# A change to a kernel

A Trainium2 kernel in raw Bass for eight cores. Each change is traced through the code before it is run; then its result is given, and at the end why.

## The inputs

From the reference program:

~~~python
kernel_name = 'mk_decoder_preln_d1_seqx_r4_022de9'
~~~

The reference program's inputs, by name, type and shape, before any split over the cores:

~~~text
x: float32 [4, 512, 1024]
ctx_4096: float32 [4, 64, 1024]
mask_SxS2_bk0: bool [512, 64]
L0_attn_ln_w: float32 [1024]
L0_attn_ln_b: float32 [1024]
L0_attn_Wq: float32 [1024, 1024]
L0_attn_Wk: float32 [256, 1024]
L0_attn_Wv: float32 [256, 1024]
L0_attn_Wo: float32 [1024, 1024]
L0_xattn_w_q: float32 [1024, 1024]
L0_xattn_w_k: float32 [256, 1024]
L0_xattn_w_v: float32 [256, 1024]
L0_xattn_w_out: float32 [1024, 1024]
L0_ffn_route_w: float32 [8, 1024]
L0_ffn_A: float32 [8, 16, 1024]
L0_ffn_Bw: float32 [8, 1024, 16]
~~~

## The kernel

This version passes the check below. Parts that the changes do not touch are left out, as marked.

~~~python
from contextlib import ExitStack
import concourse.bass as bass
from concourse import mybir
F32 = mybir.dt.float32
F16 = mybir.dt.float16
BF16 = mybir.dt.bfloat16
I32 = mybir.dt.int32
U8 = mybir.dt.uint8
ACT = mybir.ActivationFunctionType
ALU = mybir.AluOpType
AX = mybir.AxisListType
CORES = 8
P = 128
B, S, D = 4, 512, 1024
HALVES = CORES // B
SQ = S // HALVES
C = 64
H, G, DH = 32, 8, 32
R = H // G
E, LR = 8, 16
NT = S // P
QT = SQ // P
KC = D // P
KV = G * DH
# ... lines 25 to 32 left out
PAIRS = R // 2
HP = H // 2
PER_G = PAIRS * NT
STEPS = HP * NT
LATE = KC * D // 2
class Chain:
    def __init__(self, eng, sem):
        self.eng, self.sem, self.n = eng, sem, 0
    def link(self, ins):
        self.n += 1
        ins.then_inc(self.sem, 1)
        self.eng.wait_ge(self.sem, self.n)
# ... lines 45 to 49 left out
def rsqrt(eng, ch, out, v, tmp, iters=3):
# ... lines 51 to 67 left out
def norm_factors(dve, ch, norm, t):
    own = slice(t, t + 1)
    v, r = norm["va"][:, own], norm["rs"][:, own]
    tmp = norm["tmp"][:, own]
    ch.link(dve.tensor_scalar(v, norm["mv"][:, t, 1:2], EPS, None, ALU.add))
# ... lines 73 to 77 left out
    ch.link(dve.tensor_scalar(v, norm["mv"][:, t, 0:1], -1.0, None, ALU.mult))
    return dve.tensor_tensor(v, v, r, ALU.mult)
def normalise(act, z, norm, xt, t):
    return act.activation(z[:, t, :], xt[:, t, :], ACT.Identity, scale=norm["rs"][:, t:t + 1], bias=norm["va"][:, t:t + 1])
def ring_wait(eng, sem, use, ring):
    if use >= ring:
# ... lines 84 to 94 stand in the diff
    ch.link(dve.tensor_scalar(mean, total, 1.0 / size, None, ALU.mult))
    ch.link(dve.tensor_scalar(steps, pos, mean, None, ALU.mult))
    ch.link(dve.tensor_scalar(steps.bitcast(I32), steps.bitcast(I32), EXPONENT, None, ALU.bitwise_and))
    return dve.tensor_scalar(steps, steps, 1.5, None, ALU.mult)
def round_row(eng, row, step):
    return eng.tensor_scalar(row, row, step, step, ALU.add, ALU.subtract)
# ... lines 101 to 103 left out
def rows_of_wo(keep):
    places = [keep["Wo"]] + keep["late"]
    rows = [p[:].bitcast(F32).rearrange("p (j n) -> p j n", n=D) for p in places]
    return [r[:, j, :] for r in rows for j in range(r.shape[1])]
def project(nc, a, keep):
    ctx = ExitStack()
    with ctx:
        def sb(name, shape, dt):
            return ctx.enter_context(nc.sbuf_tensor("p_" + name, shape, dt))
        def sem(name):
            return ctx.enter_context(nc.semaphore("p_" + name))
        xt, wm, wr, cst, headsK, headsQ, Vs, id16 = (keep[n] for n in ("xt", "wm", "wr", "cst", "headsK", "headsQ", "Vs", "id16"))
        id32, wsum_o, pos_o = keep["id32"], keep["wsum_o"], keep["pos_o"]
        nat_o = rows_of_wo(keep)
        raw_k = sb("raw_k", [P, KC, KV], F32)
        raw_v = sb("raw_v", [P, KC, KV], F32)
# ... lines 120 to 126 stand in the diff
        ones = keep["ones"]
        magic = sb("magic", [P, 1], F32)
        junk = sb("junk", [P, 2, D], BF16)
        wsum = sb("wsum", [P, 2], F32)
        wpart = sb("wpart", [P, KC // 2], F32)
# ... lines 132 to 147 stand in the diff
        sq = sb("sq", [P, NT], F32)
# ... lines 149 to 151 left out
        psA = ctx.enter_context(nc.psum_tensor("p_psA", [P, 4, S], F32))
        psT = [ctx.enter_context(nc.psum_tensor(f"p_psT{i}", [P, S], F32)) for i in range(2)]
        psX = ctx.enter_context(nc.psum_tensor("p_psX", [P, S], F32))
        psW = ctx.enter_context(nc.psum_tensor("p_psW", [P, 5], F32))
        lnw_rows = psA[:, 0:2].rearrange("p a n -> p (a n)")
        lnb_rows = psA[:, 2:4].rearrange("p a n -> p (a n)")
        psQ = [psT[0][:], psT[1][:], psX[:], psA[:, 0]]
        GUESS_K, TOTAL_V, TOTAL_K, TOTAL_Q, GUESS_O = range(5)
        x_in = [sem(f"x_in{t}") for t in range(NT)]
        ident_in, ln_in, angles_in, pos_k_in, pos_o_in = sem("ident_in"), sem("ln_in"), sem("angles_in"), sem("pos_k_in"), sem("pos_o_in")
# ... lines 162 to 168 stand in the diff
        q_full = sem("q_full")
        guessed_k, guessed_o, nat_k_round = sem("guessed_k"), sem("guessed_o"), sem("nat_k_round")
        summed_k, summed_v, summed_q = sem("summed_k"), sem("summed_v"), sem("summed_q")
        totalled, total_read = sem("totalled"), sem("total_read")
# ... lines 173 to 176 left out
        limited = [sem(f"limited{n}") for n in range(3)]
        limited_act, limited_dve = sem("limited_act"), sem("limited_dve")
        cos_k, turned_k, k_hi, k_lo = sem("cos_k"), sem("turned_k"), sem("k_hi"), sem("k_lo")
# ... lines 180 to 191 stand in the diff
        def unit_in(u):
            n, kp = divmod(u, KP)
# ... lines 194 to 199 left out
        def own_heads(i):
# ... lines 201 to 207 stand in the diff
            return own[:, :, DH:2 * DH], turn_c[:, buf, at].rearrange("p (h d) -> p h d", d=DH), own[:, :, 0:DH]
# ... lines 209 to 216 stand in the diff
            sp.dma_start(raw_v[:], a["wvT"].rearrange("p (k n) -> p k n", k=KC)).then_inc(raw_v_in, 16)
            sp.dma_start(raw_k[:], a["wkT"].rearrange("p (k n) -> p k n", k=KC)).then_inc(raw_k_in, 16)
            for k in range(KC):
                sp.dma_start(raw_q[:, k, :], a["wqT"][:, k * D:(k + 1) * D]).then_inc(raw_q_in[k], 16)
            nat = a["wo_nat"].rearrange("(p j) n -> p j n", p=P)
            for j in range(ROWS_O):
                sp.dma_start(nat_o[j], nat[:, j, :]).then_inc(nat_o_in[j], 16)
        @block.tensor
        def _(pe):
            def total(use, chunks):
                if use == TOTAL_V:
                    pe.wait_ge(total_read, 1)
                elif use >= TOTAL_K:
                    pe.wait_ge(scaled[(WV, WK, WQ)[use - TOTAL_K]], 1)
                for i, src in enumerate(chunks):
                    mm = pe.matmul(psW[:, use:use + 1], ones[:], src, start=(i == 0), stop=(i == len(chunks) - 1))
                mm.then_inc(totalled, 1)
            def transpose_act(t):
                pe.wait_ge(q_magic, t + 1)
                for n in range(2):
                    ring_wait(pe, t_free, 2 * t + n, 2)
                    for j in range(KP):
# ... lines 239 to 271 stand in the diff
                    pe.wait_ge(limited_act, LIMITED_ON_ACT.index(u) + 1)
                elif u in LIMITED_ON_DVE:
                    pe.wait_ge(limited_dve, LIMITED_ON_DVE.index(u) + 1)
                else:
# ... lines 276 to 291 stand in the diff
                for n in range(2):
                    act.wait_ge(t_full, 2 * t + n + 1)
                    act.activation(aT[:, KP * n:KP * n + KP, t * P:(t + 1) * P], psT[n][:].rearrange("p (k q) -> p k q", k=KP),
                                   ACT.Copy, bias=-MAGIC).then_inc(t_free, 1)
# ... lines 296 to 298 left out
            def limit_unit(u):
                act.wait_ge(clipped[WQ], u + 1)
                act.activation(unit_out(u), unit_in(u), ACT.Copy, bias=-MAGIC).then_inc(limited_act, 1)
            def values_high(t):
                act.wait_ge(kv_full, t + 1)
                act.activation(Vs[:, t, :, 0:DH], psA[:, t, KV:2 * KV].rearrange("p (g d) -> p g d", g=G), ACT.Copy,
                               scale=sx[:, t:t + 1]).then_inc(v_hi, 1)
# ... lines 306 to 310 left out
            def queries_high(i):
# ... lines 312 to 315 left out
                buf, at = turn_half(i)
# ... lines 317 to 321 left out
            def sum_wq(i):
                for k in (2 * i, 2 * i + 1):
                    act.wait_ge(raw_q_in[k], 16)
                if i >= 1:
                    act.wait_ge(summed_q, i)
# ... lines 327 to 338 stand in the diff
            add_pair(raw_v[:], wsum[:, 0:1]).then_inc(summed_v, 1)
# ... lines 340 to 368 stand in the diff
                pool.wait_ge(tok_scale, t // 2 + 1)
                pool.tensor_scalar(y[t], y[t], sq[:, t:t + 1], MAGIC, ALU.mult, ALU.add).then_inc(q_magic, 1)
            def divide(n, w):
                pool.wait_ge(scaled[n], 1)
                pool.tensor_scalar(w, w, wr[:, n:n + 1], MAGIC, ALU.mult, ALU.add).then_inc(rounded[n], 1)
# ... lines 374 to 379 left out
            def limit_unit(u):
                pool.wait_ge(clipped[WQ], u + 1)
                pool.tensor_scalar(unit_out(u), unit_in(u), 1.0, -MAGIC, ALU.mult, ALU.add).then_inc(limited[WQ], 1)
            def turn_keys(t):
                pool.wait_ge(cos_k, t + 1)
                own = slice(t * KV, (t + 1) * KV)
                pool.tensor_tensor(turn_c[:, 0, own], turn_c[:, 0, own], turn_s[:, 0, own], ALU.add).then_inc(turned_k, 1)
            def keys_low():
                pool.wait_ge(k_hi, 1)
                k_ = headsK.rearrange("p t g c -> p (t g) c")
                pool.tensor_tensor(k_[:, :, 2 * DH:], turn_c[:, 0].rearrange("p (h d) -> p h d", d=DH), k_[:, :, 0:DH],
                                   ALU.subtract).then_inc(k_lo, 1)
# ... lines 392 to 398 stand in the diff
                pool.tensor_tensor(lower, whole, upper, ALU.subtract)
            pool.wait_ge(raw_v_in, 16)
            divide(WV, raw_v[:])
# ... lines 402 to 406 left out
            limit(WK, raw_k[:], Wt[:, :, 0:KV])
            to_integers(2)
            to_integers(3)
# ... lines 410 to 422 stand in the diff
            for i in range(HALF_TURNS):
# ... lines 424 to 430 left out
        def _(dve):
# ... lines 432 to 435 left out
            dve.wait_ge(ident_in, 16)
            ch.link(dve.tensor_copy(id16[:], id32[:]))
            def stats(t):
                dve.wait_ge(x_in[t], 16)
                tile_stats(dve, ch, mv[:, t, :], bn[:, t, :], xt[:, t, :], held[:, 0:1])
# ... lines 441 to 447 stand in the diff
                for _ in range(3):
# ... lines 449 to 458 left out
            def largest(t):
                add_bias(t)
                ins = dve.tensor_reduce(am[:, t:t + 1], y[t], AX.X, ALU.max, apply_absolute_value=True)
                if t % 2 == 1:
                    ch.link(ins)
# ... lines 464 to 468 left out
            def scale_of(n, use, size):
                dve.wait_ge(totalled, use + 1)
                ch.link(dve.tensor_scalar(wm[:, n:n + 1], psW[:, use:use + 1], 1.0 / size, EPS, ALU.mult, ALU.max))
                dve.reciprocal(wr[:, n:n + 1], wm[:, n:n + 1]).then_inc(scaled[n], 1)
            def clip(n, w):
                return dve.tensor_scalar(w, w, MAGIC + 1, MAGIC - 1, ALU.min, ALU.max).then_inc(clipped[n], 1)
            def clip_unit(u):
# ... lines 476 to 480 left out
                if u in LIMITED_ON_DVE:
                    dve.wait_ge(clipped[WQ], u + 1)
                    dve.tensor_scalar(unit_out(u), unit_in(u), MAGIC, None, ALU.subtract).then_inc(limited_dve, 1)
# ... lines 484 to 490 stand in the diff
            def turn_keys(t):
                dve.wait_ge(v_hi, t + 1)
                turn(psA[:, t, 0:KV], KV, sx_k[:, t:t + 1], t, 0, t * KV).then_inc(cos_k, 1)
                dve.scalar_tensor_tensor(Vs[:, t, :, DH + 1:], psA[:, t, KV:2 * KV].rearrange("p (g d) -> p g d", g=G),
                                         sx[:, t:t + 1], Vs[:, t, :, 0:DH], ALU.mult, ALU.subtract).then_inc(kv_free, 1)
            stats(0)
# ... lines 497 to 505 stand in the diff
            dve.wait_ge(total_read, GUESS_K + 1)
            ch.link(dve.tensor_scalar(step_k[:], pos_k[:], guess[:], None, ALU.mult))
            ch.link(dve.tensor_scalar(step_k[:].bitcast(I32), step_k[:].bitcast(I32), EXPONENT, None, ALU.bitwise_and))
# ... lines 509 to 526 stand in the diff
            ch.link(dve.tensor_scalar(sx_k[:], sx[:], wm[:, WK:WK + 1], 1.0 / SHRINK, ALU.mult, ALU.mult))
            dve.wait_ge(angles_in, 32)
            scale_of(WQ, TOTAL_Q, D * D)
            dve.wait_ge(scaled[WQ], 1)
# ... lines 531 to 551 stand in the diff
                    lower, whole, upper = query_parts(i)
                    dve.tensor_tensor(lower, whole, upper, ALU.subtract)
EARLY = PER_G + 6
# ... lines 555 to 557 left out
def rows_at(step):
    def before(step):
        return min(FIRST + 2 * step, EARLY + step, STEPS)
# ... lines 561 to 567 stand in the diff
NE = E * LR
# ... lines 569 to 575 stand in the diff
def dve_chunks(h):
    return 2 if h % 2 == 1 and h < HP * KC // (2 * KC - 2) or h in (HP - 4, HP - 3, HP - 1) else 1
def attend(nc, a, keep, parts):
    ctx = ExitStack()
    with ctx:
        def sb(name, shape, dt):
            return ctx.enter_context(nc.sbuf_tensor("a_" + name, shape, dt))
        def pb(name, shape, dt=F32):
            return ctx.enter_context(nc.psum_tensor("a_" + name, shape, dt))
        def sem(name):
            return ctx.enter_context(nc.semaphore("a_" + name))
        xt, Wo, wr, cst, headsK, headsQ, Vs, id16 = (keep[n] for n in ("xt", "Wo", "wr", "cst", "headsK", "headsQ", "Vs", "id16"))
        kB, vB, ctx_kv = keep["kB"], keep["vB"], keep["ctx_kv"]
        whole, z, norm, mb = (keep[n] for n in ("whole", "z", "norm", "mb"))
        wm, wsum_o, nat_o, nat_o_in = keep["wm"], keep["wsum_o"], rows_of_wo(keep), keep["nat_o_in"]
        step_o = keep["step_o"]
        junk = sb("junk", [P, 2, D], BF16)
# ... lines 593 to 597 left out
        st = sb("st", [P, ST_RING, 1 + PAIRS, S], F16)
# ... lines 599 to 601 left out
        nm = sb("nm", [P, 2, NT, PAIRS], F16)
# ... lines 603 to 612 left out
        psT = pb("psT", [P, 2 * S], F16)
        psM = [pb(f"psM{i}", [P, S]) for i in range(2)]
# ... lines 615 to 621 stand in the diff
        raw_in = [sem(f"raw_in{i}") for i in range(RAW_RING)]
        scaled, clipped, split_hi = sem("scaled"), sem("clipped"), sem("split_hi")
        done = [sem(f"done{i}") for i in range(RAW_RING)]
        wo_total, nat_o_round, summed_o, wo_scaled = (sem(n) for n in ("wo_total", "nat_o_round", "summed_o", "wo_scaled"))
        ctx_in, whole_in, ctx_full = sem("ctx_in"), sem("whole_in"), sem("ctx_full")
        t_full, t_free = sem("t_full"), sem("t_free")
# ... lines 628 to 634 stand in the diff
        o_scale, o_magic, o_int = sem("o_scale"), sem("o_magic"), sem("o_int")
# ... lines 636 to 642 stand in the diff
        t_order += [("out", t) for t in range(QT)]
        assert len(t_order) == T_USES
        t_place = {use: i for i, use in enumerate(t_order)}
# ... lines 646 to 688 left out
        def _(pe):
            def t_bank(*use):
                ring_wait(pe, t_free, t_place[use], 1)
                return psT
            def stack(g, n):
                bank = t_bank("stack", g, n)
# ... lines 695 to 697 left out
                for i in range(2):
                    for t in range(QT):
                        at = (S if n == 0 else 0) + i * SQ + t * P
                        mm = pe.transpose(bank[0:96, at:at + P], headsQ[:, t, R * g + 2 * n + i, :], id16[:])
                mm.then_inc(t_full, 1)
            def rows(w):
                g, pr, t = w // PER_G, w // NT % PAIRS, w % NT
                pe.wait_ge(t_free, t_place["stack", g, pr] + 1)
                bank, ring = bank_of(w)
                ring_wait(pe, m_free, w, ring)
                pe.matmul(bank[:], st[0:96, g % ST_RING, 1 + pr, t * P:(t + 1) * P], st[0:96, g % ST_RING, 0, :],
                          start=True, stop=True).then_inc(m_full, 1)
# ... lines 710 to 732 stand in the diff
                pe.matmul(psS[step % 2][:], st[0:97, g % ST_RING, 0, c * P:(c + 1) * P], st[0:97, g % ST_RING, 1 + pr, :],
                          start=True, stop=True).then_inc(s_full, 1)
            def weigh(h, t):
# ... lines 736 to 741 left out
                bank = O[h % 2]
# ... lines 743 to 748 left out
            def project_context(step):
# ... lines 750 to 754 left out
                for i, k in (divmod(n, KC) for n in share):
                    if i < 2:
                        mm = pe.matmul(psC[:, i * C:(i + 1) * C], wk[:, k, i * P:(i + 1) * P], cf[:, k, 0, :], start=(k == 0), stop=(k == KC - 1))
                    else:
                        mm = pe.matmul(psC[:, 2 * C:2 * C + KV], cf[:, k].rearrange("p a c -> p (a c)"), wv[:, k, :],
                                       start=(k == 0), stop=(k == KC - 1))
# ... lines 761 to 772 stand in the diff
            for step in range(STEPS):
                g, i = divmod(step, PER_G)
# ... lines 775 to 781 left out
                if i == MAX_AT and g + 1 < G:
                    max_rows(g + 1)
                if i in STACK_AT and g + 3 < G:
                    stack(g + 3, STACK_AT[i])
# ... lines 786 to 792 stand in the diff
                if CTX_AT <= step < CTX_AT + CTX_STEPS:
                    project_context(step)
# ... lines 795 to 801 stand in the diff
                for k in range(KC):
                    mm = pe.transpose(bank[:, k * P:(k + 1) * P], qi[:, t, k * P:(k + 1) * P], id16[:])
                mm.then_inc(t_full, 1)
            transpose_out(0)
            for t in range(QT):
                pe.wait_ge(t_free, t_place["out", t] + 1)
                for n in range(2):
                    use = STEPS + 2 * t + n
                    ring_wait(pe, m_free, use, 2)
                    for k in range(KC):
                        mm = pe.matmul(psM[use % 2][:], oT[:, t, k, :], Wo[:, k * D + n * S:k * D + (n + 1) * S], start=(k == 0), stop=(k == KC - 1))
# ... lines 813 to 819 stand in the diff
                act.wait_ge(t_full, t_place["stack", g, n] + 1)
                first, num = ((0, 2), (2, 1))[n]
                act.activation(st[0:96, g % ST_RING, first:first + num, :].rearrange("p a q -> p (a q)"), psT[0:96, 0:num * S],
# ... lines 823 to 834 stand in the diff
                    act.wait_ge(pv_done, h - 2)
                act.wait_ge(s_full, step + 1)
                act.activation(pt[:, h % 3, c, :], psS[step % 2][:], ACT.Exp).then_inc(s_free, 1)
            def split_high(i):
                n, at, cols = pieces[i]
# ... lines 840 to 848 stand in the diff
                wait_piece(act, i)
                if i == rounds[0]:
                    act.wait_ge(wo_scaled, 1)
                act.activation(w, w, ACT.Identity, scale=wr[:, WO:WO + 1], bias=magic[:]).then_inc(scaled, 1)
# ... lines 853 to 863 stand in the diff
                if step > 0:
                    exps(step)
                if step < 2:
                    lay_stack(2, step)
                if i == MAX_AT and g + 1 < G:
# ... lines 869 to 876 stand in the diff
                    else:
                        scale_piece(i)
            act.wait_ge(o_scale, 1)
            act.activation(y[:, 1, :], att[:, 1, :], ACT.Identity, scale=osq[:, 1:2], bias=magic[:]).then_inc(o_magic, 1)
            for t in range(QT):
                act.wait_ge(t_full, t_place["out", t] + 1)
# ... lines 883 to 910 left out
        def _(dve):
# ... lines 912 to 929 left out
            def split_low(i):
                n, at, cols = pieces[i]
                dve.wait_ge(split_hi, splits.index(i) + 1)
                dve.scalar_tensor_tensor(parts[n][1][:, at:at + cols], raw[:, i % RAW_RING, 0:cols], UP, parts[n][0][:, at:at + cols],
                                         ALU.mult, ALU.subtract).then_inc(done[i % RAW_RING], 1)
            def clip_piece(i):
                w = raw[:, i % RAW_RING, :]
                dve.wait_ge(scaled, rounds.index(i) + 1)
                dve.tensor_scalar(w, w, MAGIC + 1, MAGIC - 1, ALU.min, ALU.max).then_inc(clipped, 1)
# ... lines 939 to 946 stand in the diff
                maxima(w)
            dve.wait_ge(mask_in, 16)
            dve.tensor_scalar(mb[:], mk[:], -MASKED, MASKED, ALU.mult, ALU.add)
            for step in range(STEPS):
# ... lines 951 to 954 left out
                if h >= 1 and c < dve_chunks(h - 1):
# ... lines 956 to 963 stand in the diff
                    dve.tensor_scalar(cst[:, 3:4], wm[:, WO:WO + 1], 1.0 / QB, None, ALU.mult)
# ... lines 965 to 1001 left out
            ch.link(dve.tensor_scalar(va, norm["mv"][:, :, 1], EPS, None, ALU.add))
            rsqrt(dve, ch, rs, va, norm["tmp"][:])
            ch.link(dve.tensor_scalar(va, norm["mv"][:, :, 0], -1.0, None, ALU.mult))
# ... lines 1005 to 1009 left out
NH = 2 * R
# ... lines 1011 to 1014 left out
def finish(nc, a, keep, parts, out):
    ctx = ExitStack()
    with ctx:
        def sb(name, shape, dt):
            return ctx.enter_context(nc.sbuf_tensor("b_" + name, shape, dt))
        def pb(name, shape, dt=F32):
            return ctx.enter_context(nc.psum_tensor("b_" + name, shape, dt))
        def sem(name):
            return ctx.enter_context(nc.semaphore("b_" + name))
# ... lines 1024 to 1046 left out
        xt = keep["xt"]
# ... lines 1048 to 1066 left out
        psX = [pb(f"psX{i}", [P, S]) for i in range(2)]
        psQ = [pb(f"psQ{i}", [P, S]) for i in range(2)]
        psW = [pb(f"psW{i}", [P, S]) for i in range(2)]
        psC = pb("psC", [P, NH, C])
        psV = pb("psV", [P, S])
        O = psV[:, 0:4 * 2 * (DH + 1)].rearrange("p (a h c) -> p a h c", a=4, h=2)
        fixed = sem("fixed")
# ... lines 1074 to 1115 left out
        def _(pe):
# ... lines 1117 to 1153 left out
            def scores(u):
                t, gp = divmod(u, GP)
                if t == 0:
                    pe.wait_ge(q_free, gp + 1)
                if u == 0:
                    pe.wait_ge(fixed, 1)
                    pe.wait_ge(ctx_lo, 1)
                ring_wait(pe, c_free, u, 1)
                pe.matmul(psC[:], idb[:], bc(mb[:, t, :], 1, NH), start=True, stop=False)
                for i in range(2):
                    g = 2 * gp + i
                    q = [p[:, g, t * P:(t + 1) * P] for p in qT]
                    mm = products(psC[:, R * i:R * i + R, :], three(q, [p[:, g] for p in kB]), first=False, last=(i == 1))
                mm.then_inc(c_full, 1)
# ... lines 1168 to 1202 left out
            def expert_rows(t):
                pe.wait_ge(x_free, x_place["ln3", t, 1] + 1)
                bank = q_bank(q_exp(t))
# ... lines 1206 to 1209 left out
            def transpose_wh(t):
                pe.wait_ge(wh_ready, t + 1)
                bank = x_bank("wh", t, 0)
                pe.transpose(bank[:, 0:P], wh[:, t].rearrange("p e r -> p (e r)"), idf[:]).then_inc(x_full, 1)
            def expert_out(t, n):
                pe.wait_ge(x_free, x_place["wh", t, 0] + 1)
# ... lines 1216 to 1222 stand in the diff
            for gp in range(2):
# ... lines 1224 to 1332 left out
            def stats(t):
                tile_stats(dve, ch, norm["mv"][:, t, :], norm["bn"][:, t, :], xt[:, t, :], held[:])
# ... lines 1335 to 1421 left out
def build(nc, a, out):
    ctx = ExitStack()
    with ctx:
        def sb(name, shape, dt):
            return ctx.enter_context(nc.sbuf_tensor(name, shape, dt))
# ... lines 1427 to 1429 left out
        keep = {
            "xt": sb("xt", [P, NT, D], F32),
# ... lines 1432 to 1435 left out
            "id16": sb("id16", [P, P], F16),
            "id32": sb("id32", [P, P], F32),
            "ones": sb("ones", [P, P], F32),
            "late": [sb(f"wq_late_{p}", [P, LATE], F16) for p in ("hi", "lo")],
            "wsum_o": sb("wsum_o", [P, 1 + ROWS_O], F32),
            "pos_o": sb("pos_o_rows", [P, ROWS_O], F32),
            "step_o": sb("step_o", [P, ROWS_O], F32),
            "nat_o_in": [ctx.enter_context(nc.semaphore(f"nat_o_in{j}")) for j in range(ROWS_O)],
# ... lines 1444 to 1453 left out
        parts = {n: [sb(f"{n}_{p}", [P, cols], F16)[:] for p in ("hi", "lo")] for n, cols in SPLITS}
# ... lines 1455 to 1459 left out
def kernel(x, ctx_4096, mask_SxS2_bk0, L0_attn_ln_w, L0_attn_ln_b, L0_attn_Wq, L0_attn_Wk, L0_attn_Wv, L0_attn_Wo,
# ... lines 1461 to 1473 left out
        return ((np.arange(rows, dtype=np.float32) + np.float32(0.5)) * np.float32(D // LANES)).reshape(P, rows // P)
    shared = {
# ... lines 1476 to 1478 left out
        "woT": chunked(np.asarray(L0_attn_Wo).T),
        "wk_nat": np.asarray(L0_attn_Wk),
# ... lines 1481 to 1488 stand in the diff
        "wv": chunked(np.asarray(L0_xattn_w_v).T),
        "wout": chunked(np.asarray(L0_xattn_w_out).T),
# ... lines 1491 to 1495 left out
    for core in range(CORES):
        b, half = divmod(core, HALVES)
        own = slice(half * SQ, (half + 1) * SQ)
# ... lines 1499 to 1508 left out
~~~

## The check

Each version is built for the chip and then run in the instruction-level simulator with its race detector on. The run must end, and the outputs must be finite and agree with the reference within bounds. A version can fail by a data race, a semaphore race, a deadlock, NaN or inf, wrong values, a read of memory that it has not written, or a refusal by the build. The simulator fills memory that was never written with NaN and refuses most reads of bytes that still belong to an earlier tile.

## Change 1, to the kernel above

~~~diff
--- before.py
+++ after.py
@@ -84,11 +84,12 @@
         eng.wait_ge(sem, use - ring + 1)
 def keep_warm(pe, num, bank, lhs, rhs):
     for _ in range(num):
-        pe.matmul(bank[:], lhs, rhs, start=True, stop=True)
-WARM_KEYS, WARM_QUERIES, WARM_OUT, WARM_NORM = 10, 8, 10, 24
+        pe.matmul(bank, lhs, rhs, start=True, stop=True)
+WARM_KEYS, WARM_QUERIES, WARM_OUT, WARM_NORM = 20, 8, 10, 24
 WARM_PROJECT = 24
 WARM_TURN = (5, 7)
 WARM_EXPERT = (19, 2, 2)
+SUMS_PROJECT = 2
 WQ, WK, WV, WO = range(4)
 ROWS_K, ROWS_O = KV // P, D // P
 def spacing(dve, ch, steps, pos, mean, total, size):
@@ -120,7 +121,6 @@
         raw_q = sb("raw_q", [P, KC, D], F32)
         nat_k = sb("nat_k", [P, ROWS_K, D], F32)
         Wt = sb("Wt", [P, KC, 2 * KV + D], F16)
-        lnc = sb("lnc", [P, 2, KC], F32)
         cs = sb("cs", [P, NT, DH], F32)
         sn = sb("sn", [P, NT, DH], F32)
         pos_k = sb("pos_k", [P, ROWS_K], F32)
@@ -132,16 +132,18 @@
         wguess = sb("wguess", [P, 1], F32)
         guess = sb("guess", [P, 1], F32)
         step_k = sb("step_k", [P, ROWS_K], F32)
-        y_first = sb("y", [P, 2, D], F32)
+        y_all = sb("y", [P, NT, D], F32)
         step_o = keep["step_o"]
         aT = sb("aT", [P, KC, S], F16)
-        turn_c = sb("turn_c", [P, 2, D], F32)
+        turn_c = sb("turn_c", [P, 3, D], F32)
         turn_s = sb("turn_s", [P, 2, D], F32)
-        y = [y_first[:, 0], y_first[:, 1], turn_s[:, 0], turn_s[:, 1]]
+        lnr = turn_c[0:1, 1:3, :]
+        y = [y_all[:, t] for t in range(NT)]
         bn = sb("bn", [P, NT, 12], F32)
         mv = sb("mv", [P, NT, 2], F32)
         va = sb("va", [P, NT], F32)
         held = sb("held", [P, 1], F32)
+        moments = sb("moments", [P, QT, 3], F32)
         rs = sb("rs", [P, NT], F32)
         tmp = sb("tmp", [P, NT], F32)
         am = sb("am", [P, NT], F32)
@@ -162,7 +164,8 @@
         nat_k_in, raw_k_in, raw_v_in = sem("nat_k_in"), sem("raw_k_in"), sem("raw_v_in")
         raw_q_in = [sem(f"raw_q_in{k}") for k in range(KC)]
         fixed = sem("fixed")
-        ln_full, ln_read = sem("ln_full"), sem("ln_read")
+        ln_full, lnw_read, ln_read = sem("ln_full"), sem("lnw_read"), sem("ln_read")
+        moment, act_stats = sem("moment"), sem("act_stats")
         tok_scale, q_magic = sem("tok_scale"), sem("q_magic")
         t_full, t_free = sem("t_full"), sem("t_free")
         kv_full, kv_free = sem("kv_full"), sem("kv_free")
@@ -180,12 +183,14 @@
         cos_done, turned, turned_last, hi_done = sem("cos_done"), sem("turned"), sem("turned_last"), sem("hi_done")
         v_hi = sem("v_hi")
         nat_o_in = keep["nat_o_in"]
+        nat_o_round = sem("nat_o_round")
         dve_links = sem("dve_links")
         block = ctx.enter_context(nc.Block())
         HALF_TURNS = 2 * QT
         UNITS_Q = KC
         KP = KC // 2
         SCALED_ON_POOL = (3, 5, 7)
+        KEYS_AFTER = {3: (0, 1), 5: (2, 3)}
         LIMITED_ON_ACT = (3, 6)
         LIMITED_ON_DVE = (7,)
         LIMITED_ON_POOL = tuple(u for u in range(UNITS_Q) if u not in LIMITED_ON_ACT + LIMITED_ON_DVE)
@@ -201,7 +206,7 @@
             n, t = divmod(i, QT)
             return headsQ[:, t, n * (H // 2):(n + 1) * (H // 2)]
         def turn_half(i):
-            return (1 + i // 2) % 2, slice(i % 2 * S, (i % 2 + 1) * S)
+            return 1 + i // 2, slice(i % 2 * S, (i % 2 + 1) * S)
         def query_parts(i):
             buf, at = turn_half(i)
             own = own_heads(i)
@@ -209,8 +214,6 @@
         @block.sync
         def _(sp):
             sp.dma_start(id32[:], a["ident"]).then_inc(ident_in, 16)
-            sp.dma_start(lnc[:, 0, :], a["ln_w"]).then_inc(ln_in, 16)
-            sp.dma_start(lnc[:, 1, :], a["ln_b"]).then_inc(ln_in, 16)
             for t in range(NT):
                 sp.dma_start(xt[:, t, :], a["x"][t * P:(t + 1) * P, :]).then_inc(x_in[t], 16)
             sp.dma_start(nat_k[:], a["wk_nat"].rearrange("(p j) n -> p j n", p=P)).then_inc(nat_k_in, 16)
@@ -239,33 +242,39 @@
                         k = KP * n + j
                         mm = pe.transpose(psT[n][:, j * P:(j + 1) * P], y[t][:, k * P:(k + 1) * P], id32[:])
                     mm.then_inc(t_full, 1)
-            pe.wait_ge(ident_in, 16)
             pe.wait_ge(ln_in, 32)
-            for i, rows in enumerate((lnw_rows, lnb_rows)):
-                for k in range(KC):
-                    mm = pe.transpose(rows[:, k * P:(k + 1) * P], lnc[:, i, k:k + 1].broadcast_to([P, P]), id32[:])
+            pe.wait_ge(fixed, 2)
+            for i in range(2):
+                for n in range(2):
+                    mm = pe.matmul(psA[:, 2 * i + n], ones[0:1, :], lnr[:, i, n * S:(n + 1) * S], start=True, stop=True)
                 mm.then_inc(ln_full, 1)
-            pe.wait_ge(fixed, 2)
             pe.wait_ge(guessed_k, 1)
             total(GUESS_K, [wguess[:]])
             pe.wait_ge(summed_v, 1)
             total(TOTAL_V, [wsum[:, 0:1]])
             pe.wait_ge(summed_k, 1)
             total(TOTAL_K, [wsum[:, 1:2]])
-            for t in range(NT):
+            for t in range(QT):
                 transpose_act(t)
-            keep_warm(pe, WARM_KEYS, psX, ones[:].bitcast(F16)[:, 0:P], Wt[:, 0, 0:S])
-            pe.wait_ge(ln_read, 1)
-            pe.wait_ge(limited[WK], 1)
-            pe.wait_ge(limited[WV], 1)
-            for t in range(NT):
+            keep_warm(pe, WARM_KEYS, psX[:, 0:2 * P], ones[:].bitcast(F16)[:, 0:P], ones[:].bitcast(F16))
+            def project_kv(t):
                 pe.wait_ge(t_free, 2 * t + 2)
                 for k in range(KC):
                     mm = pe.matmul(psA[:, t], aT[:, k, t * P:(t + 1) * P], Wt[:, k, 0:2 * KV], start=(k == 0), stop=(k == KC - 1))
                 mm.then_inc(kv_full, 1)
+            pe.wait_ge(lnw_read, 1)
+            pe.wait_ge(limited[WK], 1)
+            pe.wait_ge(limited[WV], 1)
+            project_kv(0)
             pe.wait_ge(summed_q, KC // 2)
             total(TOTAL_Q, [wpart[:, i:i + 1] for i in range(KC // 2)])
-            keep_warm(pe, WARM_QUERIES, psX, Wt[:, 0, 0:P], Wt[:, 0, 0:S])
+            project_kv(1)
+            for t in range(QT, NT):
+                transpose_act(t)
+            pe.wait_ge(ln_read, 1)
+            for t in range(QT, NT):
+                project_kv(t)
+            keep_warm(pe, WARM_QUERIES, psX[:], Wt[:, 0, 0:P], Wt[:, 0, 0:S])
             for u in range(UNITS_Q):
                 n, kp = divmod(u, KP)
                 if u in LIMITED_ON_ACT:
@@ -276,16 +285,16 @@
                     pe.wait_ge(limited[WQ], LIMITED_ON_POOL.index(u) + 1)
                 if u == KP:
                     pe.wait_ge(kv_free, 1)
+                    pe.wait_ge(guessed_o, 1)
+                    total(GUESS_O, [wsum_o[:, 0:1]])
                 for k in (2 * kp, 2 * kp + 1):
                     for t in range(QT):
                         mm = pe.matmul(psQ[2 * n + t], aT[:, k, t * P:(t + 1) * P],
                                        Wt[:, k, 2 * KV + n * S:2 * KV + (n + 1) * S], start=(k == 0), stop=(k == KC - 1))
                         if k == KC - 1:
                             mm.then_inc(q_full, 1)
-            pe.wait_ge(guessed_o, 1)
-            total(GUESS_O, [wsum_o[:, 0:1]])
             pe.wait_ge(cos_done, 1)
-            keep_warm(pe, WARM_PROJECT, psT[0], Wt[:, 0, 0:P], Wt[:, 0, 0:S])
+            keep_warm(pe, WARM_PROJECT, psT[0][:], Wt[:, 0, 0:P], Wt[:, 0, 0:S])
         @block.scalar
         def _(act):
             def lay_act(t):
@@ -327,12 +336,26 @@
                 else:
                     act.wait_ge(summed_k, 1)
                 add_pair(raw_q[:, 2 * i:2 * i + 2, :], wpart[:, i:i + 1]).then_inc(summed_q, 1)
+            def moments_of(t):
+                act.wait_ge(x_in[t], 16)
+                own = moments[:, t - QT]
+                act.activation(junk[:, t % 2, :], xt[:, t, :], ACT.Copy, scale=-1.0 / D, accum_out=own[:, 0:1]).then_inc(moment, 1)
+                act.wait_ge(moment, t - QT + 1)
+                act.activation(junk[:, t % 2, :], xt[:, t, :], ACT.Square, bias=own[:, 0:1], accum_out=own[:, 1:2]).then_inc(act_stats, 1)
+            def sum_wo(j):
+                act.wait_ge(nat_o_round, j + 1)
+                act.activation(junk[:, j % 2, :], nat_o[j], ACT.Abs, accum_out=wsum_o[:, 1 + j:2 + j])
+            act.dma_start(lnr[:, 0, :], a["ln_w"].unsqueeze(0)).then_inc(ln_in, 16)
+            act.dma_start(lnr[:, 1, :], a["ln_b"].unsqueeze(0)).then_inc(ln_in, 16)
             act.dma_start(pos_k[:], a["pos_k"]).then_inc(pos_k_in, 16)
+            act.wait_ge(fixed, 2)
+            moments_of(2)
+            moments_of(3)
             act.dma_start(cs[:], a["cos"].rearrange("(t p) d -> p t d", p=P)).then_inc(angles_in, 16)
             act.dma_start(sn[:], a["sin"].rearrange("(t p) d -> p t d", p=P)).then_inc(angles_in, 16)
             act.dma_start(pos_o[:], a["pos_o"]).then_inc(pos_o_in, 16)
-            act.wait_ge(fixed, 2)
             act.wait_ge(nat_k_in, 16)
+            act.wait_ge(act_stats, QT)
             add_pair(nat_k[:], wguess[:]).then_inc(guessed_k, 1)
             act.wait_ge(raw_v_in, 16)
             act.wait_ge(guessed_k, 1)
@@ -340,29 +363,31 @@
             act.wait_ge(nat_k_round, ROWS_K)
             act.wait_ge(summed_v, 1)
             add_pair(nat_k[:], wsum[:, 1:2]).then_inc(summed_k, 1)
-            sum_wq(0)
-            lay_act(0)
-            sum_wq(1)
-            lay_act(1)
-            sum_wq(2)
-            lay_act(2)
+            for i in range(3):
+                sum_wq(i)
+            for t in range(QT):
+                lay_act(t)
             sum_wq(3)
-            lay_act(3)
             act.wait_ge(scaled[WQ], 1)
             for u in range(UNITS_Q):
                 if u not in SCALED_ON_POOL:
                     scale_unit(u)
-                if u in (1, 2, 4, 6):
-                    values_high((1, 2, 4, 6).index(u))
+                if u in (1, 2):
+                    lay_act(QT + u - 1)
+                if u == KP - 1:
+                    act.wait_ge(nat_o_in[0], 16)
+                    act.wait_ge(summed_q, KC // 2)
+                    act.activation(junk[:, 0, :], nat_o[0], ACT.Abs, accum_out=wsum_o[:, 0:1]).then_inc(guessed_o, 1)
+                if u in KEYS_AFTER:
+                    for t in KEYS_AFTER[u]:
+                        values_high(t)
                 if u - 1 in LIMITED_ON_ACT:
                     limit_unit(u - 1)
-            act.wait_ge(pos_o_in, 16)
-            act.wait_ge(nat_o_in[0], 16)
-            act.wait_ge(summed_q, KC // 2)
-            act.activation(junk[:, 0, :], nat_o[0], ACT.Abs, accum_out=wsum_o[:, 0:1]).then_inc(guessed_o, 1)
             keys_high()
             for i in range(HALF_TURNS):
                 queries_high(i)
+                if i < SUMS_PROJECT:
+                    sum_wo(i)
         @block.gpsimd
         def _(pool):
             def to_integers(t):
@@ -392,7 +417,7 @@
             def turn_queries(i):
                 pool.wait_ge(cos_done, i + 1)
                 buf, at = turn_half(i)
-                pool.tensor_tensor(turn_c[:, buf, at], turn_c[:, buf, at], turn_s[:, buf, at], ALU.add).then_inc(turned, 1)
+                pool.tensor_tensor(turn_c[:, buf, at], turn_c[:, buf, at], turn_s[:, buf % 2, at], ALU.add).then_inc(turned, 1)
             def queries_low(i):
                 pool.wait_ge(hi_done, i + 1)
                 lower, whole, upper = query_parts(i)
@@ -410,13 +435,13 @@
             pool.wait_ge(scaled[WQ], 1)
             scale_unit(3)
             limit_unit(0)
+            limit_unit(1)
             scale_unit(5)
-            limit_unit(1)
             limit_unit(2)
+            turn_keys(0)
+            turn_keys(1)
             scale_unit(7)
             limit_unit(4)
-            turn_keys(0)
-            turn_keys(1)
             limit_unit(5)
             turn_keys(2)
             turn_keys(3)
@@ -441,7 +466,7 @@
             def weigh_centred(t):
                 if t == 0:
                     dve.wait_ge(ln_full, 2)
-                dve.scalar_tensor_tensor(y[t], xt[:, t, :], mv[:, t, 0:1], lnw_rows, ALU.subtract, ALU.mult)
+                return dve.scalar_tensor_tensor(y[t], xt[:, t, :], mv[:, t, 0:1], lnw_rows, ALU.subtract, ALU.mult)
             def ln_factors():
                 ch.link(dve.tensor_scalar(va[:], mv[:, :, 1], 1.0 + EPS, EPS * EPS, ALU.mult, ALU.add))
                 ch.link(dve.tensor_scalar(rs[:].bitcast(I32), va[:].bitcast(I32), -0.5, RSQRT_SEED, ALU.mult, ALU.add))
@@ -484,7 +509,7 @@
             def turn(src, width, scale, t, buf, at):
                 n, hd = width // DH, DH // 2
                 src = src.rearrange("p (h d) -> p h d", d=DH)
-                c_, s_ = (b_[:, buf, at:at + width].rearrange("p (h d) -> p h d", d=DH) for b_ in (turn_c, turn_s))
+                c_, s_ = (b_[:, at:at + width].rearrange("p (h d) -> p h d", d=DH) for b_ in (turn_c[:, buf], turn_s[:, buf % 2]))
                 dve.scalar_tensor_tensor(c_, src, scale, bc(cs[:, t, :], 1, n), ALU.mult, ALU.mult)
                 dve.scalar_tensor_tensor(s_[:, :, 0:hd], src[:, :, hd:DH], scale, bc(sn[:, t, 0:hd], 1, n), ALU.mult, ALU.mult)
                 return dve.scalar_tensor_tensor(s_[:, :, hd:DH], src[:, :, 0:hd], scale, bc(sn[:, t, hd:DH], 1, n), ALU.mult, ALU.mult)
@@ -497,9 +522,13 @@
             stats(1)
             weigh_centred(0)
             weigh_centred(1)
-            stats(2)
-            stats(3)
+            dve.wait_ge(act_stats, QT)
+            dve.tensor_scalar(mv[:, QT:, 0], moments[:, :, 0], -1.0, None, ALU.mult)
+            ch.link(dve.tensor_scalar(mv[:, QT:, 1], moments[:, :, 1], 1.0 / D, None, ALU.mult))
             ln_factors()
+            weigh_centred(2)
+            weigh_centred(3).then_inc(lnw_read, 1)
+            dve.wait_ge(lnw_read, 1)
             dve.wait_ge(pos_k_in, 16)
             dve.wait_ge(totalled, GUESS_K + 1)
             dve.tensor_scalar(guess[:], psW[:, GUESS_K:GUESS_K + 1], 1.0 / (D * KV), None, ALU.mult).then_inc(total_read, 1)
@@ -509,18 +538,16 @@
             ch.link(dve.tensor_scalar(step_k[:], step_k[:], 1.5, None, ALU.mult))
             for j in range(ROWS_K):
                 round_row(dve, nat_k[:, j, :], step_k[:, j:j + 1]).then_inc(nat_k_round, 1)
+            scale_of(WV, TOTAL_V, D * KV)
             largest(0)
+            scale_of(WK, TOTAL_K, D * KV)
             largest(1)
             token_scales(0)
-            scale_of(WV, TOTAL_V, D * KV)
-            weigh_centred(2)
-            weigh_centred(3)
-            scale_of(WK, TOTAL_K, D * KV)
-            largest(2)
             dve.wait_ge(rounded[WV], 1)
             clip(WV, raw_v[:])
             dve.wait_ge(rounded[WK], 1)
             clip(WK, raw_k[:])
+            largest(2)
             largest(3)
             token_scales(1)
             dve.wait_ge(scaled[WK], 1)
@@ -531,21 +558,26 @@
             ch.link(dve.tensor_scalar(sx_q[:], sx[:, 0:QT], wm[:, WQ:WQ + 1], DH**-0.5 / SHRINK, ALU.mult, ALU.mult))
             for u in range(UNITS_Q):
                 clip_unit(u)
-                if u >= 3 and u < 7:
-                    turn_keys(u - 3)
+                if u in KEYS_AFTER:
+                    for t in KEYS_AFTER[u]:
+                        turn_keys(t)
+            dve.wait_ge(totalled, GUESS_O + 1)
+            dve.wait_ge(pos_o_in, 16)
+            ch.link(spacing(dve, ch, step_o[:], pos_o[:], guess[:], psW[:, GUESS_O:GUESS_O + 1], D * P))
             for i in range(HALF_TURNS):
                 buf, at = turn_half(i)
-                if i == 2:
-                    dve.wait_ge(k_lo, 1)
+                if i == QT:
+                    dve.wait_ge(turned_k, NT)
                 dve.wait_ge(q_full, i + 1)
                 turn(psQ[i], S, sx_q[:, i % QT:i % QT + 1], i % QT, buf, at.start).then_inc(cos_done, 1)
+                if i < SUMS_PROJECT:
+                    dve.wait_ge(nat_o_in[i], 16)
+                    round_row(dve, nat_o[i], step_o[:, i:i + 1]).then_inc(nat_o_round, 1)
                 if i == HALF_TURNS - 1:
                     dve.wait_ge(cos_done, i + 1)
-                    dve.tensor_tensor(turn_c[:, buf, at], turn_c[:, buf, at], turn_s[:, buf, at], ALU.add).then_inc(turned_last, 1)
+                    dve.tensor_tensor(turn_c[:, buf, at], turn_c[:, buf, at], turn_s[:, buf % 2, at], ALU.add).then_inc(turned_last, 1)
             ch.link(dve.tensor_scalar(cst[:, 1:2], wm[:, WV:WV + 1], 1.0 / SHRINK, None, ALU.mult))
             dve.tensor_scalar(cst[:, 2:3], cst[:, 1:2], QB, None, ALU.mult)
-            dve.wait_ge(totalled, GUESS_O + 1)
-            spacing(dve, ch, step_o[:], pos_o[:], guess[:], psW[:, GUESS_O:GUESS_O + 1], D * P)
             for i in range(HALF_TURNS):
                 if low_on_dve(i):
                     dve.wait_ge(hi_done, i + 1)
@@ -561,7 +593,7 @@
     return range(before(step), before(step + 1))
 LOAD_LAG = 3
 ST_RING = 4
-T_USES = 2 * G + G + QT
+T_USES = 2 * G + PAIRS + G - 1 + QT
 PIECE = D
 RAW_RING = 3
 UP = 64.0
@@ -569,7 +601,7 @@
 SPLITS = (("wq", KC * D - LATE), ("ra", KC * (NE + E)))
 STREAM = (("wq", KC * D - LATE), ("ra", KC * (NE + E)), ("woT", KC * D))
 STREAM_STEPS = STEPS - 4
-ROUNDS_EARLY, SUMS_EARLY, SUM_STEPS, TOTAL_AT = 4, 3, (1, 3, 5, 7, 9), 12
+TOTAL_AT = 12
 WHOLE = (("wk", KC * KV), ("wv", KC * KV), ("bw", D))
 CTX_AT, CTX_STEPS = STEPS // 4, STEPS * 3 // 4 - 1
 EARLY_PAIRS = HP - 4
@@ -615,7 +647,7 @@
         psS = [pb(f"psS{i}", [P, S]) for i in range(2)]
         psC = pb("psC", [P, S])
         psO = [pb(f"psO{i}", [P, S]) for i in range(2)]
-        first_banks = psM + psO + psS
+        first_banks = psM + psS + psO
         wo_sum = psC[:, 2 * C + KV:2 * C + KV + 1]
         O = [bank[:, 0:NT * (DH + 1)].rearrange("p (t c) -> p t c", t=NT) for bank in psO]
         fixed = sem("fixed")
@@ -628,7 +660,6 @@
         m_full, m_free = sem("m_full"), sem("m_free")
         s_full, s_free = sem("s_full"), sem("s_free")
         zeroed = sem("zeroed")
-        max_laid = sem("max_laid")
         max_row = [sem(f"max_row{i}") for i in range(2)]
         lo_dve, lo_pool = sem("lo_dve"), sem("lo_pool")
         pv_done, o_free = sem("pv_done"), sem("o_free")
@@ -636,7 +667,7 @@
         mask_in, ln_scale = sem("mask_in"), sem("ln_scale")
         dve_links = sem("dve_links")
         block = ctx.enter_context(nc.Block())
-        t_order = [("stack", 0, 0), ("stack", 0, 1), ("stack", 1, 0), ("max", 0), ("stack", 1, 1), ("stack", 2, 0), ("stack", 2, 1)]
+        t_order = [("stack", 0, 0), ("stack", 0, 1), ("first_max", 0), ("first_max", 1), ("stack", 1, 0), ("stack", 1, 1), ("stack", 2, 0), ("stack", 2, 1)]
         assert rows_at(2).stop >= 2 * PER_G and rows_at(1).stop <= 2 * PER_G
         for g in range(G):
             t_order += [("max", g + 1)] * (g + 1 < G) + [("stack", g + 3, n) for n in range(2) if g + 3 < G]
@@ -710,23 +741,21 @@
             def max_rows(g):
                 pe.wait_ge(m_free, PER_G * (g + 1))
                 bank = t_bank("max", g)
-                if g == 0:
-                    for pr in range(PAIRS):
-                        for t in range(NT):
-                            mm = pe.transpose(bank[0:1, pr * S + t * P:pr * S + (t + 1) * P], nm[:, 0, t, pr:pr + 1], id16[:])
-                    mm.then_inc(t_full, 1)
-                    return
                 for t in range(NT):
                     mm = pe.transpose(bank[0:PAIRS, t * P:(t + 1) * P], nm[:, g % 2, t, :], id16[:])
+                mm.then_inc(t_full, 1)
+            def first_max_rows(pr):
+                pe.wait_ge(m_free, NT * (pr + 1))
+                bank = t_bank("first_max", pr)
+                for t in range(NT):
+                    mm = pe.transpose(bank[0:1, t * P:(t + 1) * P], nm[:, 0, t, pr:pr + 1], id16[:])
                 mm.then_inc(t_full, 1)
             def scores(step):
                 g, pr, c = step // PER_G, step // NT % PAIRS, step % NT
                 if step == 0:
                     pe.wait_ge(fixed, 2)
-                if step == 0:
-                    pe.wait_ge(max_laid, PAIRS - 1)
-                elif step == PER_G - NT:
-                    pe.wait_ge(t_free, t_place["max", 0] + 1)
+                if step < PER_G and c == 0:
+                    pe.wait_ge(t_free, t_place["first_max", pr] + 1)
                 elif step % PER_G == 0:
                     pe.wait_ge(max_row[g % 2], 16 * PAIRS * ((g + 1) // 2))
                 ring_wait(pe, s_free, step, 2)
@@ -761,12 +790,15 @@
                 if step == CTX_AT + CTX_STEPS - 1:
                     mm.then_inc(ctx_full, 1)
             stack(0, 0)
+            for w in range(NT):
+                rows(w)
             stack(0, 1)
-            for w in range(PER_G):
+            for w in range(NT, PER_G):
                 rows(w)
+            first_max_rows(0)
+            scores(0)
+            first_max_rows(1)
             stack(1, 0)
-            max_rows(0)
-            scores(0)
             stack(1, 1)
             for w in range(PER_G, FIRST):
                 rows(w)
@@ -786,7 +818,7 @@
                 if h >= 2:
                     weigh(h - 2, c)
                 if step == TOTAL_AT:
-                    pe.wait_ge(summed_o, ROWS_O)
+                    pe.wait_ge(summed_o, ROWS_O - SUMS_PROJECT)
                     for j in range(ROWS_O):
                         mm = pe.matmul(wo_sum, keep["ones"][:], wsum_o[:, 1 + j:2 + j], start=(j == 0), stop=(j == ROWS_O - 1))
                     mm.then_inc(wo_total, 1)
@@ -795,7 +827,7 @@
             for h in range(HP - 2, HP):
                 for t in range(NT):
                     weigh(h, t)
-            keep_warm(pe, WARM_OUT, psS[0], st[0:96, 0, 0, 0:P], st[0:96, 0, 0, :])
+            keep_warm(pe, WARM_OUT, psS[0][:], st[0:96, 0, 0, 0:P], st[0:96, 0, 0, :])
             def transpose_out(t):
                 pe.wait_ge(o_int, t + 1)
                 bank = t_bank("out", t)
@@ -813,7 +845,7 @@
                     mm.then_inc(m_full, 1)
                     if t == 0 and n == 0:
                         transpose_out(1)
-            keep_warm(pe, WARM_NORM, psS[0], st[0:96, 0, 0, 0:P], st[0:96, 0, 0, :])
+            keep_warm(pe, WARM_NORM, psS[0][:], st[0:96, 0, 0, 0:P], st[0:96, 0, 0, :])
         @block.scalar
         def _(act):
             def lay_stack(g, n):
@@ -823,12 +855,10 @@
                                ACT.Copy).then_inc(t_free, 1)
             def lay_max(g):
                 act.wait_ge(t_full, t_place["max", g] + 1)
-                if g == 0:
-                    for pr in range(PAIRS):
-                        act.activation(st[96:97, 0, 1 + pr, :], psT[0:1, pr * S:(pr + 1) * S],
-                                       ACT.Copy).then_inc(t_free if pr == PAIRS - 1 else max_laid, 1)
-                    return
                 act.activation(ms[:, g % 2, :], psT[0:PAIRS, 0:S], ACT.Copy).then_inc(t_free, 1)
+            def lay_first_max(pr):
+                act.wait_ge(t_full, t_place["first_max", pr] + 1)
+                act.activation(st[96:97, 0, 1 + pr, :], psT[0:1, 0:S], ACT.Copy).then_inc(t_free, 1)
             def exps(step):
                 h, c = divmod(step, NT)
                 if h >= 3 and c == 0:
@@ -840,9 +870,9 @@
                 wait_piece(act, i)
                 act.activation(parts[n][0][:, at:at + cols], raw[:, i % RAW_RING, 0:cols], ACT.Copy, scale=UP).then_inc(split_hi, 1)
             def sum_wo(j):
-                act.wait_ge(nat_o_round, j + 1)
-                if j >= 2:
-                    act.wait_ge(summed_o, j - 1)
+                act.wait_ge(nat_o_round, j - SUMS_PROJECT + 1)
+                if j >= SUMS_PROJECT + 2:
+                    act.wait_ge(summed_o, j - SUMS_PROJECT - 1)
                 act.activation(junk[:, j % 2, :], nat_o[j], ACT.Abs, accum_out=wsum_o[:, 1 + j:2 + j]).then_inc(summed_o, 1)
             def scale_piece(i):
                 w = raw[:, i % RAW_RING, :]
@@ -853,11 +883,10 @@
             act.wait_ge(fixed, 1)
             lay_stack(0, 0)
             lay_stack(0, 1)
+            lay_first_max(0)
+            exps(0)
+            lay_first_max(1)
             lay_stack(1, 0)
-            for j in range(SUMS_EARLY):
-                sum_wo(j)
-            lay_max(0)
-            exps(0)
             lay_stack(1, 1)
             for step in range(STEPS):
                 g, i = divmod(step, PER_G)
@@ -869,8 +898,8 @@
                     lay_max(g + 1)
                 if i in STACK_AT and g + 3 < G:
                     lay_stack(g + 3, STACK_AT[i])
-                if step in SUM_STEPS:
-                    sum_wo(SUMS_EARLY + SUM_STEPS.index(step))
+                if 1 <= step <= ROWS_O - SUMS_PROJECT:
+                    sum_wo(SUMS_PROJECT + step - 1)
                 for i in pieces_at(step):
                     if i in splits:
                         split_high(i)
@@ -939,8 +968,6 @@
             def round_wo(j):
                 dve.wait_ge(nat_o_in[j], 16)
                 round_row(dve, nat_o[j], step_o[:, j:j + 1]).then_inc(nat_o_round, 1)
-            for j in range(ROUNDS_EARLY):
-                round_wo(j)
             for w in range(PER_G):
                 maxima(w)
             for w in range(PER_G, FIRST):
@@ -956,8 +983,8 @@
                     low(h - 1, c)
                 if h >= 3 and c == 2:
                     divide(h - 3)
-                if step < ROWS_O - ROUNDS_EARLY:
-                    round_wo(ROUNDS_EARLY + step)
+                if SUMS_PROJECT + step < ROWS_O:
+                    round_wo(SUMS_PROJECT + step)
                 if step == TOTAL_AT:
                     dve.wait_ge(wo_total, 1)
                     weight_scale(dve, ch, wm, wr, WO, wo_sum, D * D).then_inc(wo_scaled, 1)
@@ -1216,7 +1243,7 @@
                 bank = w_bank("expert", t, n)
                 pe.matmul(bank[:], whT[:, t, :], bw[:, n * S:(n + 1) * S], start=True, stop=True).then_inc(w_full, 1)
             def fill(num):
-                keep_warm(pe, num, psC, parts["wq"][0][:, 0:P], parts["wq"][0][:, 0:S].rearrange("p (h c) -> p h c", c=C))
+                keep_warm(pe, num, psC[:], parts["wq"][0][:, 0:P], parts["wq"][0][:, 0:S].rearrange("p (h c) -> p h c", c=C))
             for t in range(QT):
                 transpose_z("ln", t)
                 fill(WARM_TURN[t])
@@ -1481,8 +1508,8 @@
         "wo_nat": np.asarray(L0_attn_Wo),
         "pos_k": positions(KV),
         "pos_o": positions(D),
-        "ln_w": np.ascontiguousarray(np.asarray(L0_attn_ln_w).reshape(KC, P).T),
-        "ln_b": np.ascontiguousarray(np.asarray(L0_attn_ln_b).reshape(KC, P).T),
+        "ln_w": np.asarray(L0_attn_ln_w),
+        "ln_b": np.asarray(L0_attn_ln_b),
         "ident": np.eye(P, dtype=np.float32),
         "wq": np.ascontiguousarray(chunked(np.asarray(L0_xattn_w_q).T).reshape(P, KC, G, P).transpose(0, 2, 1, 3).reshape(P, -1)),
         "wk": chunked(np.asarray(L0_xattn_w_k).T),
~~~

### Trace

1. Hunks, in order.
- `keep_warm` takes an AP; WARM_KEYS is 20; SUMS_PROJECT is 2.
- `lnc` goes; `y_all` holds 4 rows, `turn_c` 3 rows, and `lnr` is partition 0 of turn_c rows 1 and 2; `moments` is new.
- New semaphores: lnw_read, moment, act_stats and the project nat_o_round.
- `turn_half` gives buffers 1 and 2, with turn_s indexed by `buf % 2`.
- The ln DMAs move to the ACT queue.
- PE builds the ln rows with K=1 matmuls and splits tokens into 0-1 and 2-3; GUESS_O moves to u==KP.
- ACT computes moments for tiles 2 and 3, moves lay_act(2), lay_act(3) and values_high, and sums two Wo rows.
- Pool and DVE are reordered.
- Attend: `first_max` uses, the first_banks order, and six remaining Wo sums.
- Host: ln_w and ln_b go over plain.

2. Space. Printed project tiles: raw_q 32768, raw_k, raw_v and nat_k 24576, Wt 24576, cs and sn 1024, junk 4096, y 16384, aT 8192, turn_c 12288, turn_s 8192. That is 132096 bytes. Keep tiles deduced from use (xt, Wo, late, heads, Vs, identities, ones) come to about 73000. About 205 KB stands against about 212,800 bytes. Whether kB, vB and the other keep tiles exist at that moment is in left-out lines, so the total cannot be formed. Nothing printed overflows.

3. Are the ln rows written before they are read? ACT issues two DMAs, each 16 on ln_in, and PE waits `ln_in, 32`; only the full count admits it, which the Trainium skill requires. `ones` is covered by `fixed, 2`. The matmul `ones[0:1, :]` by `lnr[:, i, n*S:(n+1)*S]` has K=1, M=128, N=512 and one bank each: i=0 fills psA banks 0 and 1, i=1 banks 2 and 3. Operands are SBUF fp32 from partition 0. Legal. DVE overwrites turn_c rows 1 and 2 only in the query turns, long after its `ln_full, 2`.

4. PE lost `wait_ge(ident_in, 16)`; who covers id32 now? DVE waits ident_in before its first copy. PE reaches `transpose_act(0)` behind total(TOTAL_V), which waits on DVE's total_read, and behind q_magic, which follows DVE's tok_scale. The load is ordered through DVE.

5. DVE lost stats(2) and stats(3), hence x_in[2] and x_in[3]. `moments_of(2)` waits x_in[2] on ACT, then a Copy accumulates -x/D. `act.wait_ge(moment, 1)` precedes the Square that uses it as bias; t=3 waits 2. DVE waits `act_stats, 2` before reading moments or xt[:, 2]. Values: column 0 negated is the mean, and column 1 / D is the centred variance. moments column 2 is unread. The first tensor_scalar has no link, but the second follows it on a FIFO engine and is linked. The junk slices are 0 and 1, and ACT waits act_stats 2 before add_pair reuses them.

6. psA reuse. Banks 0 and 1 hold lnw: weigh_centred(3) increments lnw_read after all four readers, and PE waits it before project_kv(0). Banks 2 and 3 hold lnb: PE waits ln_read before project_kv(2). The ln_read increment is left out; it was already the gate for all of psA. DVE's largest(2) and largest(3) read banks 2 and 3 while PE writes 0 and 1, so no bank is shared.

7. A cycle among PE, ACT, DVE and Pool? DVE runs to clip(WK) needing only totalled 3 and rounded[WV], rounded[WK]; PE gives totalled 3 before transpose_act. lay_act(0) and (1) follow two transposes whose q_magic needs tok_scale 1. PE project_kv(0) needs t_free 2 and the limits, then TOTAL_Q needs summed_q 4, which ACT gives after lay_act(1). DVE then sets scaled[WQ]. ACT does units 0 and 1, then lay_act(2), whose transposes PE issues right after project_kv(1); t_full counts 5 to 8 stay in order. psT use 4 waits t_free 3, the prior tenant of bank 0. No cycle.

8. The unit loop. ACT at u=3 gives v_hi 1 and 2; DVE does clips 0-3, then turn_keys(0) and (1). At u=4 limit_unit(3) waits clipped 4, which DVE set before those turns. v_hi 3 and 4 come at u=5; DVE asks for them after clip 5, whose scaling Pool issued before limit_unit(2). Pool's turn_keys(0) waits cos_k 1, after clip 3, and scale_unit(3) is earlier on Pool. The last trips: scale_unit(7) precedes limit_unit(4), and clip 7 needs it. Pool's limited order 0, 1, 2, 4, 5 matches the index PE uses.

9. GUESS_O at u=4: PE waits kv_free 1 (DVE's turn_keys(0), freeing psA bank 0, which is psQ[3]), guessed_o (ACT u=3) and scaled[WQ], so psW has no pending reader. totalled becomes 5, where DVE waits after all clips. round_row(nat_o[0]) follows that wait, hence follows ACT's raw read. spacing is linked before step_o becomes a scalar.

10. Turn buffers. i=0,1 use turn_c[1] and turn_s[1]; i=2,3 use turn_c[2] and turn_s[0]. Keys used turn_s[0], and `turned_k, NT` at i=2 covers Pool's four reads. keys_low's turn_c[0] is no longer overwritten, so dropping k_lo is sound here.

11. Project sum_wo(0) and (1) carry no increment. Attend's PE reads wsum_o columns 1 and 2 behind summed_o 6, produced by later ACT instructions on a FIFO engine. In attend, j=2..7 wait nat_o_round 1..6; j=4 waits summed_o 1, the earlier junk[:, 0] user. DVE rounds j=2+step at steps 0-5, and ACT consumes at steps 1-6, one step behind. Total 8 columns by step 12.

12. T_USES: 16 + 2 + 7 + 2 = 27; the list gives 8 + 7 + 10 + 2 = 27. PE order is stack00, stack01, first_max 0, first_max 1, stack10, stack11, as listed; ACT lays them in that order with exps(0) between. scores(0) waits t_free 3, set by lay_first_max(0); first_max_rows(1) waits t_free 3 and m_free 8. scores(4) waits t_free 4. No cycle.

13. Why first_banks changed: scores(0) now writes psS[0] with only m_free 4 guaranteed. The order psM, psS, psO puts rows 2 and 3 in psS, so m_free 4 frees them; rows 4 and 5 sit in psO. Rows 6 and 7 depend on bank_of, which is left out; six banks in rotation would put them in psM. maxima, which should write nm before m_free, is left out too.

14. keep_warm callers all pass APs in the printed code. The first warm-up now reads only `ones`, 256 fp16 columns into half of psX, behind `fixed`.

15. No printed line breaks. The riskiest new access is scores(0) into psS[0], closed by `pe.wait_ge(m_free, NT * (pr + 1))` with the new bank order. Remaining doubt sits in SBUF space and unseen lines; the forecast is a pass.

Verdict before the run: it passes the check (chance of passing: 80 in 100).

### Result

The version passed the check. It also gave the right result on a Trainium2 chip.

## Why change 1 passed

A near version failed with a data race:

~~~text
PsumBankConflict: PSUM bank conflict (core 0): PE WRITE(a_psS0) and the earlier DVE READ(a_psS0) both use PSUM bank 3, partitions 0-31, and nothing orders them: the earlier instruction is DVE instruction #114 and engine PE is only synchronized with DVE instructions through #113.
Prior Instruction I-2488 : DVE TensorReduce wait:S[a_m_full]>=5 out=[dt.float16@a_nm_set+1:[[16, 128], [1, 1]]] in=[dt.float32@a_psS0_set:[[512, 128], [1, 512]]] op=AluOpType.max axis=AxisListType.X negate=True  update:S[a_m_free]++1
[cut]
~~~

From that version to this one:

~~~diff
--- before.py
+++ after.py
@@ -648,5 +648,5 @@
         psC = pb("psC", [P, S])
         psO = [pb(f"psO{i}", [P, S]) for i in range(2)]
-        first_banks = psM + psO + psS
+        first_banks = psM + psS + psO
         wo_sum = psC[:, 2 * C + KV:2 * C + KV + 1]
         O = [bank[:, 0:NT * (DH + 1)].rearrange("p (t c) -> p t c", t=NT) for bank in psO]
~~~

The easiest place to break is the first score tile. `scores(0)` writes `psS[0]`, and this change lowers what precedes it. Before, `max_rows(0)` waited `PER_G * (g + 1)`, 8 reads, so every first-group maximum had left its bank. Now `first_max_rows(0)` waits `pe.wait_ge(m_free, NT * (pr + 1))`, 4 reads, and the wait on `first_max` 0 adds no later row.

So the bank order decides. With `first_banks = psM + psS + psO`, rows 2 and 3 lie in `psS`, both inside the 4 counted reads; rows 4 and 5 lie in `psO`.

The near version kept `psM + psO + psS`, which puts row 4 in `psS[0]`. Its message shows this: the DVE reduce waiting `S[a_m_full]>=5` reads `a_psS0`, and PE is synchronized only through the instruction before it. The message names that read and a PE write of `a_psS0`; the only PE write of that bank printed between the wait for 4 reads and the wait for 8 in `first_max_rows(1)` is `scores(0)`. The old order was safe in the earlier kernel because of the wait for 8.

The rule is in the message and also in the Trainium skill's PSUM page: two engines on one bank and quadrant need an order. The mapping through `bank_of` is left out, but the message agrees with it. The near version on a chip: not run.

The trace in hindsight. The forecast was right, and step 13 decided it: it gave the bank order and the count of 4 that the near version's message confirms.

Step 7 is false in "needing only totalled 3 and rounded[WV], rounded[WK]": DVE also waits for `ln_full` 2, `act_stats` 2 and `pos_k_in` 16, among others. These come from loads and from ACT and PE work issued earlier, so its finding of no cycle holds.

The other counts recount correctly: 132096 bytes, 27 uses, `t_free` 3 and 4, `summed_o` 6. Steps 2, 6 and 13 leaned on left-out lines. The result settles the build's space and, for this run, `bank_of` and the unseen `ln_read` increment.

To carry over. When a wait before a PSUM write is lowered from all reads to the first few, list which bank each remaining unread row occupies and check that the write's bank is none of them.
